# A change to a kernel

A Trainium2 kernel in raw Bass. Each change is traced through the code before it is run; then its result is given, and at the end why.

## The inputs

The reference program's inputs, by name, type and shape:

~~~text
x: float32 [8, 256, 512]
ctx_2048: float32 [8, 256, 512]
L0_attn_Wq: float32 [512, 2048]
L0_attn_Wk: float32 [512, 512]
L0_attn_Wv: float32 [512, 512]
L0_attn_Wo: float32 [2048, 512]
L0_attn_bo: float32 [512]
L0_xattn_ssm_kernel: float32 [32, 512]
L0_xattn_D: float32 [32]
L0_ffn_w_gate_up: float32 [4096, 512]
L0_ffn_w_proj: float32 [512, 2048]
~~~

## The kernel

This version passes the check below. Parts that the changes do not touch are left out, as marked.

~~~python
import itertools
from contextlib import ExitStack
import concourse.bass as bass
import numpy as np
from concourse import mybir
F32 = mybir.dt.float32
F16 = mybir.dt.float16
BF16 = mybir.dt.bfloat16
I32 = mybir.dt.int32
U16 = mybir.dt.uint16
ALU = mybir.AluOpType
ACT = mybir.ActivationFunctionType
AX_X = mybir.AxisListType.X
AX_XY = mybir.AxisListType.XY
ABSMAX = bass.bass_isa.ReduceOp.absmax
P = 128
B, S, D = 8, 256, 512
TT = S // P
DB = D // P
NH, NG, DH = 32, 8, 64
REP = NH // NG
# ... lines 22 to 31 left out
CB = NH * DH // P
CAUSAL = S + P
HM, HD = 32, 8
ND = HD // 2
NP = HD * ND + HD // 2
WRAP = HD + ND - 1
LB = D // P
HID = 4 * D
HB = HID // P
# ... lines 41 to 46 stand in the diff
P_BLOCKS = B
assert FIRST_GUT + (SHARES - 1) * GUT == 2 * HID // P and FIRST_PT // PT_OF_BLOCK + SHARES - 1 == P_BLOCKS
# ... lines 49 to 54 left out
SQ = 32
# ... lines 56 to 59 left out
BIAS_ROWS = 6
# ... lines 61 to 77 stand in the diff
    gu_t = w_gu[FIRST_GUT * P:, :].rearrange("(b i p) d -> b p i d", i=GUT, p=P)
    p_t = w_p.rearrange("(r p) (b d) -> b p r d", p=P, b=P_BLOCKS)
    guq_tiles = guq_d.rearrange("(i p) d -> p i d", p=P)
    guq_t = guq_d[FIRST_GUT * P:, :].rearrange("(b i p) d -> b p i d", i=GUT, p=P)
    pq_t = pq_d.rearrange("(r p) (b d) -> b p r d", p=P, b=P_BLOCKS)
    with ExitStack() as stack:
        def sem(name):
            return stack.enter_context(nc.semaphore(name))
        def sb_in(where):
            return lambda name, shape, dt=F32: where.enter_context(nc.sbuf_tensor(name, shape, dt))
        sb = sb_in(stack)
        bank = stack.enter_context(nc.psum_tensor("bank", [P, 8, 512], F32))
# ... lines 90 to 92 left out
        ln2_mv = sb("ln2_mv", [P, B * TT, 2])
        x2_mv = sb("x2_mv", [P, TT, 2])
        ln_var = sb("ln_var", [P, TT])
# ... lines 96 to 101 stand in the diff
            w_lo = sb1("w_lo", [P, DB, NH * DH + 2 * KV], F16)
            hT_halves = sb1("hT_halves", [P, 2 * DB, S], F16)
            xin = sb1("xin", [P, TT, D])
            parts = sb1("parts", [P, RING, 2, 2, S])
            ctx_hi = sb1("ctx_hi", [P, CB, S], F16)
            ctx_lo = sb1("ctx_lo", [P, CB, S], F16)
# ... lines 108 to 132 left out
            dcol = sb1("dcol", [HM, 1])
# ... lines 134 to 138 left out
        with ExitStack() as p2:
            sb2 = sb_in(p2)
            x2r = sb2("x2r", [P, B * TT, D])
            hbuf = sb2("hbuf", [P, 2 * TT, D])
            ln2_var = sb2("ln2_var", [P, B * TT])
# ... lines 144 to 150 stand in the diff
                qT = sb2a("qT", [P, LB, B, HM, WRAP])
                prod = sb2a("prod", [P, 2, LB * B, HD * HD])
                guT = sb2a("guT", [P, DB, 2 * HID], BF16)
                pT = sb2a("pT", [P, HB, D], BF16)
# ... lines 155 to 160 stand in the diff
                stage = hbuf[:, TT:, :].rearrange("p a d -> p (a d)").rearrange("p (l s) -> p l s", l=LB)
                hid = sb3("hid", [P, 2, HB, S])
                hn_hi = sb3("hn_hi", [P, HB, S], F16)
# ... lines 164 to 168 left out
                mean = sb3("mean", [P, S // SQ])
# ... lines 170 to 176 stand in the diff
                h3_halves = (even_halves, odd_halves)
                h3_hi, h3_lo = (even_hi, odd_halves[:, 0:DB]), (even_lo, odd_halves[:, DB:])
                tail_hi, tail_lo = [guT[:, k, :].bitcast(F16).rearrange("p (c s) -> p c s", c=HB) for k in range(2)]
# ... lines 180 to 195 left out
        sc_second = sc[:, :, REP * S:].rearrange("p n (h s) -> p n h s", h=REP)
# ... lines 197 to 203 stand in the diff
        w_by, w_ternary = wffn_parts[:, 0], wffn_parts[:, 1]
# ... lines 205 to 218 left out
        WEIGHTS = {
# ... lines 220 to 231 left out
        kern_in = sem("kern_in")
# ... lines 233 to 248 left out
        later_keys_lo_done = sem("later_keys_lo_done")
# ... lines 250 to 257 stand in the diff
        rstd_done = sem("rstd_done")
# ... lines 259 to 265 left out
        unit_turned = sem("unit_turned")
        unit_summed = sem("unit_summed")
# ... lines 268 to 295 left out
        quant_stored = sem("quant_stored")
        x2r_in = [sem(f"x2r_in{n}") for n in range(2)]
        tern_in = sem("tern_in")
        qT_free = sem("qT_free")
        qT_last_free = sem("qT_last_free")
        h2_done = sem("h2_done")
# ... lines 302 to 308 stand in the diff
        halved = sem("halved")
        mix_done = sem("mix_done")
# ... lines 311 to 318 left out
        x3_done = sem("x3_done")
# ... lines 320 to 342 left out
        FIRST_QUANT_STORES, QUANT_STORES = 16 * (1 + FIRST_PT), 16 * (1 + WQT - GUT)
# ... lines 344 to 356 left out
        TURN = 512
        GU_TURNS = 2 * HID // TURN
        TURNS = GU_TURNS + HID // TURN
        SC_BANKS, PV_BANKS, SUM_BANK, WO_BANKS = (0, 1, 2), (3, 6), 7, (4, 5)
# ... lines 361 to 382 left out
        block = stack.enter_context(nc.Block())
        @block.sync
        def _(sp):
# ... lines 386 to 407 left out
            def store_ffn(f):
                sp.wait_ge(quant_step, QUANT_STEPS * (f + 1))
                sp.dma_start(guq_t[f - 1], w_ternary[:, 0:GUT, :]).then_inc(quant_stored, 16)
                for half in range(PT_OF_BLOCK):
                    store_p_tile(f + 1, half, GUT + half)
# ... lines 413 to 415 left out
            def load_piece(n, dst, src):
                sp.dma_start(dst, src).then_inc(w_in[n], 16)
# ... lines 418 to 422 left out
            sp.dma_start(cos_s[:], rope_cos).then_inc(rope_in, 16)
            sp.dma_start(sin_s[:], rope_sin).then_inc(rope_in, 16)
            sp.dma_start(key_bias_s[bias_rows], key_bias).then_inc(key_bias_in, 16)
            load_piece(I_Q[1], wq_raw[:, 1], wq_t[:, :, q_cols[1]])
            load_piece(I_V, wv_raw, wv.rearrange("(k p) n -> p k n", p=P))
            for c in range(2, Q_PIECES):
# ... lines 429 to 435 stand in the diff
            load_x(1)
# ... lines 437 to 461 left out
            def place_early(b):
                place_units(b, range(EARLY))
            for n in range(2):
                store_unit(0, n)
# ... lines 466 to 474 stand in the diff
                    if c < O_PIECES - O_SHIFT:
# ... lines 476 to 478 left out
                    sp.dma_start(wo_raw[c], wo.rearrange("(k p) n -> p k n", p=P)[:, o_rows[c], :]).then_inc(wo_in[c], 16)
            sp.wait_ge(bias_done, Q_PIECES)
            load_residual(0)
# ... lines 482 to 491 stand in the diff
                load_residual(b)
# ... lines 493 to 496 left out
            def next_share(f):
                sp.wait_ge(quant_stored, QUANT_STORES * (f - 1) + FIRST_QUANT_STORES)
# ... lines 499 to 503 left out
                                           row_halves[:, i].rearrange("p v d -> p (v d)")).then_inc(hT_in, 16)
# ... lines 505 to 512 stand in the diff
            next_share(1)
            next_inputs(1)
            with sp.Fori(2, B - 2) as b:
# ... lines 516 to 522 left out
            store_ffn(B - 3)
# ... lines 524 to 533 stand in the diff
                tiles = slice(X2_LOADS[n].start, X2_LOADS[n].stop)
                rows = x2_d[tiles.start * P:tiles.stop * P]
                sp.dma_start(x2r[:, tiles, :], rows.rearrange("(n p) d -> p n d", p=P)).then_inc(x2r_in[n], 16)
# ... lines 537 to 549 stand in the diff
                    sp.dma_start_transpose(h3_halves[p][:, :, i * P:(i + 1) * P],
# ... lines 551 to 556 left out
            def store_rows(b):
                sp.wait_ge(y_done, TT * (b + 1))
                sp.dma_start(out_t[b], x2r[:, bass.ds(TT * b, TT), :]).then_inc(out_stored, 16)
            sp.wait_ge(tern_in, 16 * TURNS)
# ... lines 561 to 579 left out
        def _(pe):
# ... lines 581 to 736 left out
            def top(n):
                where, part = TOP_AT[n]
                square, ones = square_and_ones(n)
# ... lines 740 to 742 left out
                        pe.wait_ge(wscale_step, SCALE_STEPS * (n - 1) + 1)
# ... lines 744 to 750 stand in the diff
# ... lines 751 to 805 left out
            def convolve_some(n, batches, rows):
                p = n % 2
# ... lines 808 to 824 stand in the diff
# ... lines 825 to 828 left out
            convolve_some(1, slice(0, B), (3,)).then_inc(y_filled, 1)
            for h in range(2, AHEAD):
                pe.wait_ge(y_free, h - 1)
                convolve(h, h)
# ... lines 833 to 842 stand in the diff
                mm.then_inc(to_filled, 1)
# ... lines 844 to 847 left out
            def turn_h3_tile(b, i, to):
                pe.wait_ge(h3_done, TT * b + i + 1)
                for k in range(DB):
                    mm = pe.transpose(bank[:, to + i, k * P:(k + 1) * P], hbuf[:, i, k * P:(k + 1) * P], ident_s[:])
                mm.then_inc(t3_filled, 1)
# ... lines 853 to 855 left out
            def first_up():
                for i in range(TT):
                    pe.wait_ge(h3_lo_done, i + 1)
                    own = slice(i * P, (i + 1) * P)
                    for half in range(2):
                        for t in range(2):
                            dst = bank[:, 2 * half, t * S + own.start:t * S + own.stop]
                            col = half * HID + t * P
                            for k in range(DB):
                                pe.matmul(dst, guT[:, k, col:col + P], h3_hi[0][:, k, own], start=(k == 0), stop=False)
                                mm = pe.matmul(dst, guT[:, k, col:col + P], h3_lo[0][:, k, own], start=False, stop=(k == DB - 1))
# ... lines 867 to 887 left out
            def down(b, last=False, tail=False):
                hi, lo, to = (tail_hi, tail_lo, 6) if tail else (hn_hi, hn_lo, 4)
                for c in range(HB):
# ... lines 891 to 894 left out
                    for i in range(TT) if not tail or c < TAIL_BOTH else ():
                        pe.matmul(bank[:, to + i, :], hi[:, c, i * P:(i + 1) * P], pT[:, c, :], start=(c == 0), stop=False)
                        mm = pe.matmul(bank[:, to + i, :], lo[:, c, i * P:(i + 1) * P], pT[:, c, :], start=False,
# ... lines 898 to 900 left out
                for i in range(TT) if tail else ():
                    for c in range(TAIL_BOTH, HB):
                        pe.matmul(bank[:, to + i, :], hi[:, c, i * P:(i + 1) * P], pT[:, c, :], start=False, stop=False)
                        mm = pe.matmul(bank[:, to + i, :], lo[:, c, i * P:(i + 1) * P], pT[:, c, :], start=False,
                                       stop=(c == HB - 1))
                    mm.then_inc(down_filled, 1)
            def ffn(b, p, first=False, last=False, turned=True):
# ... lines 908 to 918 left out
# ... lines 919 to 925 stand in the diff
            turn_out_tile(0, FIRST_OUT)
            pe.wait_ge(first_mixed, 2)
            convolve_some(AHEAD - 1, slice(1, B), (3,))
# ... lines 929 to 932 left out
            convolve_some(AHEAD - 1, slice(1, B), (0,)).then_inc(y_filled, 1)
            turn_h3_tile(0, 1, FIRST_TURN3)
            pe.wait_ge(tern_in, 16 * TURNS)
# ... lines 936 to 945 left out
        def _(act):
# ... lines 947 to 973 left out
            def high_ctx(b, g, first):
# ... lines 975 to 977 left out
                act.activation(ctx_hi[:, 2 * g:2 * g + 2, :], ctx32[:, g % 2], ACT.Copy).then_inc(ctx_hi_done, 1)
# ... lines 979 to 991 left out
            def soften(b, g):
                s = sc[:, g % 3]
                act.wait_ge(sc_filled, NG * b + g + 1)
                act.activation(s.rearrange("p (n c) -> p n c", n=3), bank[:, 0:3, :], ACT.Tanh,
# ... lines 996 to 1001 stand in the diff
# ... lines 1002 to 1004 left out
                    if step < TT:
# ... lines 1006 to 1011 stand in the diff
                            act.activation(row_halves[:, i, 0], xin[:, i, :], ACT.Copy, scale=ACT_SCALE).then_inc(hT_hi_done, 1)
# ... lines 1013 to 1020 left out
                for n in range(EARLY):
# ... lines 1022 to 1027 stand in the diff
                act.copy(dst[:, :, :, 0:HD], src)
                act.copy(dst[:, :, :, HD:WRAP], src[:, :, :, 0:WRAP - HD]).then_inc(qT_free, 1)
            def last_batch():
                b = B - 1
                for step in range(STEPS):
                    if step == CUT_SLOT:
                        act.wait_ge(quant_step, QUANT_STEPS * (b - 1) + DIGITS)
                    if step < NG:
# ... lines 1036 to 1041 stand in the diff
                        high_ctx(b, step - 3, False)
                    if 2 <= step < 2 + LATE:
                        high_unit(b, EARLY + step - 2)
# ... lines 1045 to 1053 stand in the diff
                raw, hi, _ = WEIGHTS[n]
                act.wait_ge(w_in[n], 16)
                act.activation(hi, raw, ACT.Square, accum_out=wmax[:, n:n + 1]).then_inc(row_summed, 1)
                act.wait_ge(row_summed, n)
                act.activation(square_and_ones(n)[0], ident_s[:], ACT.Copy, scale=wmax[:, n:n + 1]).then_inc(row_squared, 1)
# ... lines 1059 to 1119 left out
            first_batch()
# ... lines 1121 to 1137 stand in the diff
            def split_out(b):
                for i in range(TT):
                    tokens = outT16[:, :, bass.ds(b, 1), i * (HM // TT):(i + 1) * (HM // TT)]
                    act.copy(out_planes[:, i],
                             tokens.rearrange("p l a h (r v) -> p v l (a h r)", v=2)).then_inc(planes_done, 1)
            def join_rows(b, i):
                act.wait_ge(planes_in, 16 * TT * (b - 1))
                act.wait_ge(x3_done, TT * (b - 1) + i + 1)
                act.copy(out_rows[:, i].bitcast(U16).rearrange("p (d v) -> p v d", v=2), token_planes[:, i]).then_inc(rows_done, 1)
            def high3(b, p, at=OUT):
                for i in range(TT):
                    act.wait_ge(t3_filled, TT * b + i + 1)
                    act.activation(h3_hi[p][:, :, i * P:(i + 1) * P], bank[:, at + i, :].rearrange("p (k s) -> p k s", k=DB),
                                   ACT.Copy, scale=ACT_SCALE).then_inc(h3_hi_done, 1)
            def square_of(b, p, n, first):
                act.wait_ge(hid_done, HB // 2 * b + n + 1)
# ... lines 1154 to 1203 left out
        def _(dve):
# ... lines 1205 to 1399 left out
            def standardise_x2(n):
# ... lines 1401 to 1407 left out
                if n >= 2 * TT:
# ... lines 1409 to 1417 stand in the diff
                        scale_digits(b - 1, 0)
# ... lines 1419 to 1427 left out
                    if 4 <= step < 6:
# ... lines 1429 to 1436 stand in the diff
                    statistics(x2r[:, n, :], i, (2 * B - 1) * TT + i, ln2_mv[:, n, :])
                for n in range(X2_EARLY, B * TT):
                    standardise_x2(n)
            def first_batch():
# ... lines 1441 to 1468 left out
                low_unit(0, 3)
# ... lines 1470 to 1478 stand in the diff
                rotate(0, 7, True)
# ... lines 1480 to 1532 left out
            def mix(h, p, first=False):
                dve.wait_ge(y_filled, h + 1)
                mix_behind(h, p, slice(0, LB * B))
                if not first:
                    dve.wait_ge(mix_done, h)
                mix_ahead(h, p, slice(0, LB * B)).then_inc(y_free, 1)
# ... lines 1539 to 1544 left out
            def mix_behind(h, p, b):
                y, q, slots = views(h, p, b)
                behind = ND * HD
# ... lines 1548 to 1553 left out
            def mix_ahead(h, p, b):
                y, q, slots = views(h, p, b)
                ahead = [[HD, ND], [1, HD]]
                return dve.tensor_tensor(windows(slots, 0, ahead), windows(y, 0, ahead), windows(q, 0, [[1, ND], [1, HD]]), ALU.mult)
            def gather(h, p, b=slice(0, LB * B), terms=ND):
                if terms == ND:
                    dve.wait_ge(halved, h + 1)
# ... lines 1561 to 1578 stand in the diff
                for i in range(TT):
                    residual_tile(b, i)
            def residual_of_rows(b):
# ... lines 1582 to 1588 stand in the diff
                for i in range(TT):
                    tok = x2r[:, bass.ds(TT * b + i, 1), :].rearrange("p a d -> p (a d)")
                    standardise(hbuf[:, i, :], tok, i, B + 3 + b, h3_done)
# ... lines 1592 to 1597 left out
            def gated(b, p, n):
                dve.wait_ge(silu_done, HB // 2 * b + n + 1)
                dve.scalar_tensor_tensor(hid[:, p, 2 * n:2 * n + 2, :].rearrange("p a s -> p (a s)"), bank[:, 2 + n % 2, :],
                                         1.0 / ACT_SCALE, silu[:, n % 2], ALU.mult, ALU.mult).then_inc(hid_done, 1)
            def mean_square(b, at=4):
                dve.wait_ge(sum_filled, b + 1)
                dve.transpose(sumT[:], bank[:, at, 0:S]).then_inc(sum_turned, 1)
# ... lines 1605 to 1692 left out
        def _(pool):
# ... lines 1694 to 1742 left out
                    add_parts(b + 1, n)
# ... lines 1744 to 1752 stand in the diff
                early, rest = slice(0, X2_EARLY), slice(X2_EARLY, B * TT)
                for step in range(STEPS):
                    if step >= 4:
                        low_ctx(b, step - 4)
                    if 1 <= step < NG + 1:
# ... lines 1758 to 1763 stand in the diff
                        pool.wait_ge(x2_mv_done, B - 1)
# ... lines 1765 to 1767 left out
# ... lines 1768 to 1780 stand in the diff
# ... lines 1781 to 1787 left out
                for step in range(2, STEPS):
                    if step == 6:
                        pool.wait_ge(w_rounded, 1)
# ... lines 1791 to 1798 stand in the diff
# ... lines 1799 to 1813 left out
            def halve(h, p):
                pool.wait_ge(y_free, h + 1)
# ... lines 1816 to 1833 stand in the diff
                wait_apart(pool, square_done, HB // 2 * b + n + 1)
                if n == 0:
                    pool.tensor_copy(sqsum[:, p], square[:, 0]).then_inc(sqsum_done, 1)
                else:
                    pool.wait_ge(sqsum_done, HB // 2 * b + n)
                    pool.tensor_tensor(sqsum[:, p], sqsum[:, p], square[:, n % 2], ALU.add).then_inc(sqsum_done, 1)
                if n == HB // 2 - 1:
                    pool.wait_ge(sqsum_done, HB // 2 * (b + 1))
                    pool.tensor_tensor(sqsum[:, p, 0:S], sqsum[:, p, 0:S], sqsum[:, p, S:], ALU.add).then_inc(sqsum_joined, 1)
            def inverse_rms(b):
                pool.wait_ge(mean_done, b + 1)
                pool.tensor_tensor(rms[:], mean[:], exponent[:].to_broadcast([P, S // SQ]), ALU.pow).then_inc(rms_done, 1)
# ... lines 1846 to 1864 left out
def shape_constants():
# ... lines 1866 to 1873 left out
    at = np.arange(S, dtype=np.float64) - S // 2
    slopes = np.array(SLOPES, dtype=np.float64)[:, None] * BIAS_SCALE * np.ones(S)
    query_bias = np.stack(pieces(slopes) + pieces(-slopes * at))
    key_bias = np.zeros((BIAS_ROWS, S), dtype=np.float16)
    key_bias[0:BIAS_ROWS // 2] = at
    key_bias[BIAS_ROWS // 2:BIAS_ROWS] = 1.0
    return cos, sin, key_bias, query_bias, np.eye(P, dtype=np.float32)
def kernel(x, ctx_2048, L0_attn_Wq, L0_attn_Wk, L0_attn_Wv, L0_attn_Wo, L0_attn_bo, L0_xattn_ssm_kernel, L0_xattn_D,
# ... lines 1882 to 1884 left out
    def by_units(w):
        return np.asarray(w).reshape(D, -1, REP, HALF, 2).transpose(0, 1, 4, 3, 2).reshape(D, -1)
    def by_halves(w):
        return np.asarray(w).reshape(NG, REP, 2, SQ, D).transpose(0, 2, 1, 3, 4).reshape(NH * DH, D)
    c = np.asarray(ctx_2048).reshape(B, HM, HD, LB, P).transpose(1, 4, 3, 0, 2)[:, ::-1]
# ... lines 1890 to 1896 stand in the diff
    arrays = {n: np.ascontiguousarray(a) for n, a in arrays.items()}
    nc = bacc.Bacc("TRN2", target_bir_lowering=False, num_devices=1, dynamic_dma_scratch_size=1024)
    aps = [nc.dram_tensor(n, a.shape, mybir.dt.from_np(a.dtype), kind="ExternalInput").ap() for n, a in arrays.items()]
# ... lines 1900 to 1903 left out
~~~

## The check

Each version is built for the chip and then run in the instruction-level simulator with its race detector on. The run must end, and the outputs must be finite and agree with the reference within bounds. A version can fail by a data race, a semaphore race, a deadlock, NaN or inf, wrong values, a read of memory that it has not written, or a refusal by the build. The simulator fills memory that was never written with NaN and refuses most reads of bytes that still belong to an earlier tile.

## Change 1, to the kernel above

~~~diff
--- before.py
+++ after.py
@@ -41,6 +41,7 @@
 GROUP = 64
 AHEAD = 4
 SHARES = B - 1
+CONV_GAP = 4 * (LB * B * HM * WRAP + 2 * LB * B * HD * HD) + 2 * (DB * 2 * HID + HB * D)
 WQT = 7
 GUT, FIRST_GUT = 5, 2
 FIRST_PT, PT_OF_BLOCK = 4, 2
@@ -61,17 +62,25 @@
 W_FLOOR = 2.0 ** -3
 ROOT_BIAS = 2.0 ** 64
 SCALES = 2 + Q_PIECES + 1
+CHUNKS = B
+KV_TOP, T_TOP = 2.0 ** 14, 2.0 ** 13
+TOP_FLOOR = 2.0 ** -30
+C_STEPS = 9
+TOPS_CLEARED, ONES_OF_WO, PAD_CLEARED = 4, 5, 6
+KERNEL_ADDED, KERNEL_SQUARED, KERNEL_HI, KERNEL_LO = 1, 2, 3, 4
 SCALE_STEPS = 5
 CAP = 30.0
 SLOPES = [float(np.float32(2.0) ** np.float32(-(h + 1) * 8.0 / NH)) for h in range(NH)]
-def decoder_layer(nc, x, ctx_pairs, wq, wk, wv, wo, bo, kern, dcoef, w_gu, w_p, rope_cos, rope_sin, key_bias, query_bias,
+def decoder_layer(nc, x, ctx, ctx_pairs, wq, wk, wv, wo, bo, kern, dcoef, w_gu, w_p, rope_cos, rope_sin, key_bias, query_bias,
                   ident, out):
     x2_d = nc.dram_tensor("x2_scratch", (B * S, D), F32).ap()
     halves_d = nc.dram_tensor("unit_halves", (UNITS, 4, HALF, REP, S), F16).ap()
-    kpad_d = nc.dram_tensor("kernel_padded", (HM, P + D), F32).ap()
+    kpad_d = nc.dram_tensor("kernel_padded", (HM, 2, P + D), F16).ap()
+    tops_d = nc.dram_tensor("top_squares", (P, 2), F32).ap()
     guq_d = nc.dram_tensor("gate_up_ternary", (2 * HID, D), BF16).ap()
     pq_d = nc.dram_tensor("proj_ternary", (D, HID), BF16).ap()
     x_t = x.rearrange("b (i p) d -> b p i d", p=P)
+    ctx_t = ctx.rearrange("b s d -> (b s d)").rearrange("(c p n) -> c p n", p=P, n=TT * D)
     x2_t = x2_d.rearrange("(b i p) d -> b p i d", i=TT, p=P)
     out_t = out.rearrange("b (i p) d -> b p i d", p=P)
     gu_tiles = w_gu.rearrange("(i p) d -> p i d", p=P)
@@ -96,6 +105,10 @@
         ln_rstd = sb("ln_rstd", [P, TT])
         first_silu = sb("first_silu", [P, 1])
         exponent = sb("exponent", [P, 1])
+        conv_scales = sb("conv_scales", [P, CHUNKS + 11])
+        ctx_squares, rest = conv_scales[:, 0:CHUNKS], conv_scales[:, CHUNKS:]
+        tops, c_top, c_root, c_inverse = [rest[:, 2 * n:2 * n + 2] for n in range(4)]
+        kv_scale, t_scale, y_undo = [rest[:, n:n + 1] for n in range(8, 11)]
         with ExitStack() as p1:
             sb1 = sb_in(p1)
             w_hi = sb1("w_hi", [P, DB, NH * DH + 2 * KV], F16)
@@ -144,7 +157,7 @@
             ln2_rstd = sb2("ln2_rstd", [P, B * TT])
             kv = sb2("kv", [P, 2, LB * B, NP])
             cpair = sb2("cpair", [P, AHEAD, LB * B, WRAP])
-            toep = sb2("toep", [P, AHEAD, D])
+            toep = sb2("toep", [P, AHEAD, 2, D], F16)
             outT = sb2("outT", [P, LB, B, HM, HD])
             with ExitStack() as p2a:
                 sb2a = sb_in(p2a)
@@ -155,6 +168,10 @@
                 out_planes = sb2a("out_planes", [P, TT, 2, LB, P], U16)
                 token_planes = sb2a("token_planes", [P, TT, 2, D], U16)
                 out_rows = sb2a("out_rows", [P, TT, D])
+            with ExitStack() as pc:
+                sbc = sb_in(pc)
+                sbc("conv_gap", [P, CONV_GAP // 4])
+                kvh = sbc("kvh", [P, 2, 2, LB * B, NP], F16)
             with ExitStack() as p3:
                 sb3 = sb_in(p3)
                 outT16 = outT[:].bitcast(U16)
@@ -170,7 +187,7 @@
                 rms = sb3("rms", [P, S // SQ])
                 rmsT = sb3("rmsT", [P, S])
                 ones = sb3("ones", [P, P])
-                square = toep[:, 0:2, :]
+                square = toep[:].rearrange("p a v d -> p (a v d)").bitcast(F32)[:, 0:2 * D].rearrange("p (a d) -> p a d", a=2)
                 pairs = cpair[:].rearrange("p a c n -> p (a c n)").bitcast(F16)
                 even_hi, even_lo = [pairs[:, v * DB * S:(v + 1) * DB * S].rearrange("p (k s) -> p k s", k=DB) for v in range(2)]
                 even_halves = pairs[:, 0:2 * DB * S].rearrange("p (k s) -> p k s", k=2 * DB)
@@ -197,7 +214,11 @@
         bias_rows = slice(2 * HALF, 2 * HALF + BIAS_ROWS)
         biased = slice(0, 2 * HALF + BIAS_ROWS)
         key_bias_s = xres[:, 0, 0:S // 2].bitcast(F16)
-        kpad = ctx_lo[0:HM, CB // 2:].rearrange("p c s -> p (c s)").bitcast(F32)[:, 0:P + D]
+        kern_raw, kern_junk = xin[0:HM, 0, :], xin[0:HM, 1, :]
+        kern_halves = xin[0:HM, 1, :].bitcast(F16).rearrange("p (v d) -> p v d", v=2)
+        tops_all = xin[:, 1, 0:2 * P]
+        cleared = xin[:, 1, 2 * P:3 * P]
+        pad_zeros = cleared[HM:2 * HM].bitcast(F16).rearrange("p (v n) -> p v n", v=2)
         early_squares = ctx_hi[:, CB // 2:].rearrange("p c s -> p (c s)").bitcast(F32).rearrange("p (n c) -> p n c", c=P)
         wo_square, wo_ones = wffn[:, 0, 0:P], wffn[:, 0, P:2 * P]
         wffn_parts = wffn[:].rearrange("p t n -> p (t n)").bitcast(BF16).rearrange("p (v t n) -> p v t n", v=2, t=WQT)
@@ -250,8 +271,11 @@
         wo_hi_done = sem("wo_hi_done")
         wo_lo_done = sem("wo_lo_done")
         undo_done = sem("undo_done")
-        kpad_step = sem("kpad_step")
-        kpad_stored = sem("kpad_stored")
+        ctx_in = sem("ctx_in")
+        ctx_squared = sem("ctx_squared")
+        scale_step = sem("scale_step")
+        scales_moved = sem("scales_moved")
+        kernel_step = sem("kernel_step")
         fills = sem("fills")
         ln_step = sem("ln_step")
         var_done = sem("var_done")
@@ -302,7 +326,12 @@
         t2_filled = sem("t2_filled")
         qT_done = sem("qT_done")
         toep_in = [sem(f"toep_in{p}") for p in range(AHEAD)]
+        cpair_in = [sem(f"cpair_in{p}") for p in range(AHEAD)]
         kv_ready = sem("kv_ready")
+        kv_squared = sem("kv_squared")
+        kv_hi_done = sem("kv_hi_done")
+        kv_lo_done = sem("kv_lo_done")
+        terms_added = sem("terms_added")
         y_filled = sem("y_filled")
         y_first_filled = sem("y_first_filled")
         y_free = sem("y_free")
@@ -429,7 +458,6 @@
                 load_piece(I_Q[c], wq_raw[:, c], wq_t[:, :, q_cols[c]])
             sp.dma_start(q_high[bias_rows], query_bias).then_inc(bias_in, 16)
             sp.dma_start(bo_s[:], bo.partition_broadcast(P)).then_inc(bo_in, 16)
-            sp.dma_start(kpad[:, P:P + D], kern).then_inc(kern_in, 16)
             sp.dma_start(dcol[:], dcoef.rearrange("(h a) -> h a", a=1)).then_inc(kern_in, 16)
             load_first_ffn()
             sp.wait_ge(t_filled, TT)
@@ -466,9 +494,6 @@
             for n in range(2):
                 place_unit(0, n)
             for n in range(2, UNITS):
-                if n == 8:
-                    sp.wait_ge(kpad_step, 2)
-                    sp.dma_start(kpad_d, kpad).then_inc(kpad_stored, 16)
                 store_unit(0, n)
                 place_unit(0, n)
                 for c in WO_BEHIND_UNIT.get(n, ()):
@@ -482,10 +507,15 @@
             sp.wait_ge(t_filled, 2 * TT)
             load_x(2)
             place_early(1)
-            def load_head(h, p):
-                src = bass.AP(kpad_d.tensor, h * (P + D) + 1, [[1, P], [1, D]])
-                sp.dma_start(toep[:, p, :], src).then_inc(toep_in[p], 16)
-                sp.dma_start(cpair[:, p], ctx_pairs[h]).then_inc(toep_in[p], 16)
+            def load_toep(h, p):
+                src = bass.AP(kpad_d.tensor, h * 2 * (P + D) + 1, [[1, P], [P + D, 2], [1, D]])
+                sp.dma_start(toep[:, p], src).then_inc(toep_in[p], 16)
+            def load_pairs(h, p):
+                sp.dma_start(cpair[:, p], ctx_pairs[h]).then_inc(cpair_in[p], 16)
+            def load_ctx(c):
+                if not isinstance(c, int) or c:
+                    sp.wait_ge(ctx_squared, c)
+                sp.dma_start(xin[:].rearrange("p i d -> p (i d)"), ctx_t[c]).then_inc(ctx_in, 16)
             def next_residual(b, seen):
                 sp.wait_ge(x2_stored, 16 * b)
                 sp.wait_ge(ln_step, seen)
@@ -505,8 +535,10 @@
             def next_inputs(b):
                 next_residual(b, 4 * TT * b + 2 * TT)
                 turn_rows(b + 1)
+                load_ctx(b - 1)
+                place_early(b + 1)
+                sp.wait_ge(ctx_squared, b)
                 load_x(b + 2)
-                place_early(b + 1)
             store_x2(0)
             late_units(1)
             store_first_ffn()
@@ -524,10 +556,15 @@
             next_share(B - 2)
             next_residual(B - 2, 4 * TT * (B - 2) + 2 * TT)
             turn_rows(B - 1)
+            load_ctx(B - 3)
             place_early(B - 1)
+            load_ctx(B - 2)
             store_x2(B - 2)
+            load_ctx(B - 1)
             place_units(B - 1, range(EARLY, EARLY + 1))
             next_residual(B - 1, 4 * TT * (B - 1) + 2 * TT)
+            sp.wait_ge(ctx_squared, CHUNKS)
+            sp.dma_start(kern_raw, kern).then_inc(kern_in, 16)
             for n in range(EARLY + 1, UNITS):
                 place_units(B - 1, range(n, n + 1))
             def load_x2(n):
@@ -537,13 +574,49 @@
             sp.wait_ge(unit_filled, UNITS * B)
             for n in range(2):
                 load_x2(n)
+            store_ffn(SHARES - 1)
+            sp.wait_ge(scale_step, 1)
+            sp.wait_ge(kernel_step, KERNEL_SQUARED)
+            sp.dma_start(tops_d, tops).then_inc(scales_moved, 16)
+            sp.wait_ge(scales_moved, 16)
+            sp.dma_start(tops_all, tops_d.rearrange("q v -> (q v)").partition_broadcast(P)).then_inc(scales_moved, 16)
+            sp.wait_ge(scales_moved, 32)
+            sp.wait_ge(fills, PAD_CLEARED)
+            sp.dma_start(kpad_d[:, :, 0:P], pad_zeros).then_inc(scales_moved, 16)
+            sp.wait_ge(kernel_step, KERNEL_LO)
+            sp.dma_start(kpad_d[:, :, P:P + D], kern_halves).then_inc(scales_moved, 16)
+            for h in range(2):
+                load_pairs(h, h)
+            sp.wait_ge(scales_moved, 64)
+            for h in range(2, AHEAD):
+                load_pairs(h, h)
             for h in range(AHEAD):
-                load_head(h, h)
-            store_ffn(SHARES - 1)
-            with sp.Fori(0, HM // AHEAD - 1) as n:
-                for p in range(AHEAD):
-                    sp.wait_ge(y_filled, AHEAD * n + p + 1)
-                    load_head(AHEAD * n + p + AHEAD, p)
+                load_toep(h, h)
+            for h in range(AHEAD, AHEAD + 2):
+                sp.wait_ge(kv_ready, h - AHEAD + 1)
+                sp.wait_ge(kv_squared, h - AHEAD + 1)
+                load_pairs(h, h - AHEAD)
+            def turn_weights(n):
+                if n:
+                    sp.wait_ge(tern_in, 16 * n)
+                if n < GU_TURNS:
+                    rows = slice(n * TURN, (n + 1) * TURN)
+                    sp.dma_start_transpose(guT[:, :, rows], guq_d[rows]).then_inc(tern_in, 16)
+                else:
+                    cols = slice((n - GU_TURNS) * TURN, (n - GU_TURNS + 1) * TURN)
+                    sp.dma_start_transpose(pT[:, cols.start // P:cols.stop // P, :], pq_d[:, cols]).then_inc(tern_in, 16)
+            def follow(n, h, last=False):
+                sp.wait_ge(y_filled, h + 1)
+                load_toep(h + AHEAD, n)
+                if not last:
+                    sp.wait_ge(kv_ready, h + 3)
+                    sp.wait_ge(kv_squared, h + 3)
+                    load_pairs(h + AHEAD + 2, (n + 2) % AHEAD)
+            sp.wait_ge(quant_stored, QUANT_STORES * (SHARES - 1) + FIRST_QUANT_STORES)
+            for h in range(HM - AHEAD):
+                follow(h % AHEAD, h, h >= HM - AHEAD - 2)
+                if h % 2 == 0 and h // 2 < TURNS:
+                    turn_weights(h // 2)
             def turn_halves(b, p):
                 for i in range(TT):
                     wait_apart(sp, h3_lo_done, TT * b + i + 1)
@@ -744,7 +817,7 @@
                 else:
                     pe.wait_ge(squared, 1 if n == I_K else 2)
                 if n == I_O:
-                    pe.wait_ge(fills, 4)
+                    pe.wait_ge(fills, ONES_OF_WO)
                 pe.matmul(bank[:, where, part * P:(part + 1) * P], ones, square, start=True, stop=True).then_inc(top_filled, 1)
             def first_batch():
                 pe.wait_ge(fills, 3)
@@ -808,17 +881,21 @@
                 for l in rows:
                     dst = bank[:, 4 * p + l, :].rearrange("p (b c) -> p b c", c=HD * HD)[:, batches, 0:NP]
                     for m in range(l + 1):
-                        d = l - m
-                        mm = pe.matmul(dst, toep[:, n, d * P:(d + 1) * P], kv[:, p, m * B + batches.start:m * B + batches.stop, :],
-                                       start=(m == 0), stop=(m == l))
+                        block = slice((l - m) * P, (l - m + 1) * P)
+                        hi, lo = [kvh[:, p, v, m * B + batches.start:m * B + batches.stop, :] for v in range(2)]
+                        pe.matmul(dst, toep[:, n, 0, block], hi, start=(m == 0), stop=False)
+                        pe.matmul(dst, toep[:, n, 0, block], lo, start=False, stop=False)
+                        mm = pe.matmul(dst, toep[:, n, 1, block], hi, start=False, stop=(m == l))
                 return mm
-            def convolve(h, n):
-                pe.wait_ge(kv_ready, h + 1)
+            def convolve(h, n, q=0):
+                pe.wait_ge(toep_in[n], 16 * (q + 1))
+                pe.wait_ge(kv_lo_done, h + 1)
                 convolve_some(n, slice(0, B), range(LB)).then_inc(y_filled, 1)
             pe.wait_ge(qT_free, X2_EARLY)
             pe.wait_ge(pv_free, NG * B)
             convolve(0, 0)
-            pe.wait_ge(kv_ready, 2)
+            pe.wait_ge(toep_in[1], 16)
+            pe.wait_ge(kv_lo_done, 2)
             pe.wait_ge(wo_undone, TT * B)
             convolve_some(1, slice(0, B), (0, 1))
             for n in range(X2_EARLY, B * TT):
@@ -833,10 +910,10 @@
             with pe.Fori(1, HM // AHEAD - 1) as q:
                 for n in range(AHEAD):
                     pe.wait_ge(y_free, AHEAD * q + n - 1)
-                    convolve(AHEAD * q + n, n)
+                    convolve(AHEAD * q + n, n, q)
             for n in range(AHEAD - 1):
                 pe.wait_ge(y_free, HM - AHEAD + n - 1)
-                convolve(HM - AHEAD + n, n)
+                convolve(HM - AHEAD + n, n, HM // AHEAD - 1)
             def turn_out_tile(i, to):
                 for k in range(LB):
                     mm = pe.transpose(bank[:, to + i, k * P:(k + 1) * P], stage[:, k, i * P:(i + 1) * P], ident_s[:])
@@ -919,7 +996,8 @@
                 if not first:
                     down(b - 1, last)
             pe.wait_ge(y_free, HM - 2)
-            pe.wait_ge(kv_ready, HM)
+            pe.wait_ge(toep_in[AHEAD - 1], 16 * (HM // AHEAD))
+            pe.wait_ge(kv_lo_done, HM)
             convolve_some(AHEAD - 1, slice(0, 1), range(LB)).then_inc(y_first_filled, 1)
             pe.wait_ge(y_free, HM - 1)
             pe.wait_ge(first_staged, 1)
@@ -996,6 +1074,16 @@
                                scale=cap_scale[:, g // 2:g // 2 + 1]).then_inc(tanh_done, 1)
                 act.wait_ge(tanh_done, NG * b + g + 1)
                 act.activation(s, s, ACT.Exp, scale=CAP).then_inc(exp_done, 1)
+            def square_ctx(c):
+                act.wait_ge(ctx_in, 16 * (c + 1))
+                act.activation(xin[:], xin[:], ACT.Square, accum_out=ctx_squares[:, bass.ds(c, 1)]).then_inc(ctx_squared, 1)
+            def square_kernel():
+                act.wait_ge(kernel_step, KERNEL_ADDED)
+                act.wait_ge(fills, PAD_CLEARED)
+                act.activation(kern_junk, kern_raw, ACT.Square, accum_out=tops[0:HM, 1:2]).then_inc(kernel_step, 1)
+            def high_kernel():
+                act.wait_ge(scale_step, C_STEPS)
+                act.activation(kern_halves[:, 0], kern_raw, ACT.Copy, scale=t_scale[0:HM]).then_inc(kernel_step, 1)
             def attend(b):
                 for step in range(STEPS):
                     if step == CUT_SLOT:
@@ -1006,6 +1094,8 @@
                         take_values(b, step)
                     if step >= 3:
                         high_ctx(b, step - 3, False)
+                    if step == NG + 1:
+                        square_ctx(b - 1)
                     if step == 7:
                         for i in range(TT):
                             act.wait_ge(ln_done, TT * (b + 1) + i + 1)
@@ -1022,6 +1112,17 @@
                     high_unit(b + 1, n)
                     if 1 <= n < 3:
                         spread(b, gscale, w_by, THRESHOLDS, HALVES[n - 1])
+            def square_kv(h, n, q=0, behind=False):
+                act.wait_ge(cpair_in[n], 16 * (q + 1))
+                if behind:
+                    act.wait_ge(kv_lo_done, h - 1)
+                act.activation(kv[:, n % 2, :, 0:HD], cpair[:, n, :, 0:HD], ACT.Square).then_inc(kv_squared, 1)
+            def high_kv(h, p, behind=False):
+                act.wait_ge(kv_ready, h + 1)
+                act.wait_ge(kv_squared, h + 1)
+                if behind:
+                    act.wait_ge(y_filled, h - 1)
+                act.activation(kvh[:, p, 0], kv[:, p], ACT.Copy, scale=kv_scale).then_inc(kv_hi_done, 1)
             def take_x2(n):
                 act.wait_ge(t2_filled, n + 1)
                 src, dst = turned_x2(n)
@@ -1036,6 +1137,14 @@
                         soften(b, step)
                     if step < TT:
                         take_values(b, step)
+                    if step == 0:
+                        square_ctx(b - 1)
+                    if step == 2:
+                        square_ctx(b)
+                    if step == 5:
+                        square_kernel()
+                    if step == NG:
+                        high_kernel()
                     for n in X2_BEHIND_OUTPUT.get(step - WO_AFTER, ()):
                         take_x2(n)
                     if step >= 3:
@@ -1045,9 +1154,13 @@
                     for n in X2_BEHIND_VALUES.get(step - 2, ()):
                         take_x2(n)
                 high_ctx(b, NG - 1, False)
+                square_kv(0, 0)
+                square_kv(1, 1)
                 for g in range(STEPS - WO_AFTER, NG):
                     for n in X2_BEHIND_OUTPUT.get(g, ()):
                         take_x2(n)
+                    if g >= NG - 2:
+                        high_kv(g - (NG - 2), g % 2)
                 for n in range(X2_EARLY, LAST_X2):
                     take_x2(n)
             def sum_rows(n):
@@ -1121,17 +1234,18 @@
             with act.Fori(1, B - 1) as b:
                 attend(b)
             last_batch()
-            act.wait_ge(quant_stored, QUANT_STORES * (SHARES - 1) + FIRST_QUANT_STORES)
-            for n in range(TURNS):
-                act.wait_ge(y_filled, n * (HM // TURNS) + 2)
-                if n:
-                    act.wait_ge(tern_in, 16 * n)
-                if n < GU_TURNS:
-                    rows = slice(n * TURN, (n + 1) * TURN)
-                    act.dma_start_transpose(guT[:, :, rows], guq_d[rows]).then_inc(tern_in, 16)
-                else:
-                    cols = slice((n - GU_TURNS) * TURN, (n - GU_TURNS + 1) * TURN)
-                    act.dma_start_transpose(pT[:, cols.start // P:cols.stop // P, :], pq_d[:, cols]).then_inc(tern_in, 16)
+            square_kv(2, 2, behind=True)
+            def prepare_kv(h, n, q, last=False):
+                high_kv(h, n % 2, True)
+                if not last:
+                    square_kv(h + 1, (n + 1) % AHEAD, q + (n + 1) // AHEAD, True)
+            for n in range(2, AHEAD):
+                prepare_kv(n, n, 0)
+            with act.Fori(1, HM // AHEAD - 1) as q:
+                for n in range(AHEAD):
+                    prepare_kv(AHEAD * q + n, n, q)
+            for n in range(AHEAD):
+                prepare_kv(HM - AHEAD + n, n, HM // AHEAD - 1, n == AHEAD - 1)
             def stage_out(b):
                 act.copy(stage.rearrange("p l (h r) -> p l h r", r=HD),
                          outT[:, :, bass.ds(b, 1), :, :].rearrange("p l a h r -> p l (a h) r")).then_inc(staged, 1)
@@ -1409,9 +1523,46 @@
                     dve.wait_ge(t2_filled, n - 2 * TT + 1)
                 dve.tensor_scalar(hbuf[:, n % (2 * TT), :], x2r[:, n, :], ln2_mv[:, n, 0:1], ln2_rstd[:, n:n + 1],
                                   ALU.subtract, ALU.mult).then_inc(h2_done, 1)
+            def add_skip():
+                dve.wait_ge(kern_in, 32)
+                dve.tensor_tensor(kern_raw[:, 0:1], kern_raw[:, 0:1], dcol[:], ALU.add).then_inc(kernel_step, 1)
+                dve.wait_ge(ctx_squared, CHUNKS)
+                dve.wait_ge(fills, TOPS_CLEARED)
+                dve.tensor_reduce(tops[:, 0:1], ctx_squares, AX_X, ALU.max).then_inc(scale_step, 1)
+            def find_conv_scales():
+                dve.wait_ge(scales_moved, 32)
+                dve.tensor_reduce(c_top, tops_all.rearrange("p (q v) -> p v q", v=2), AX_X, ALU.max).then_inc(scale_step, 1)
+                dve.wait_ge(scale_step, 2)
+                dve.tensor_scalar(c_root.bitcast(I32), c_top.bitcast(I32), 1, 0x7F800000,
+                                  ALU.logical_shift_right, ALU.bitwise_and).then_inc(scale_step, 1)
+                dve.wait_ge(scale_step, 3)
+                dve.tensor_scalar(c_root, c_root, ROOT_BIAS, TOP_FLOOR, ALU.mult, ALU.max).then_inc(scale_step, 1)
+                dve.wait_ge(scale_step, 4)
+                dve.reciprocal(c_inverse, c_root).then_inc(scale_step, 1)
+                dve.tensor_scalar(y_undo, c_root[:, 0:1], c_root[:, 0:1], 1.0 / (KV_TOP * T_TOP), ALU.mult, ALU.mult
+                                  ).then_inc(scale_step, 1)
+                dve.wait_ge(scale_step, 6)
+                dve.tensor_scalar(t_scale, c_inverse[:, 1:2], T_TOP, None, ALU.mult).then_inc(scale_step, 1)
+                dve.tensor_scalar(kv_scale, c_inverse[:, 0:1], c_inverse[:, 0:1], KV_TOP, ALU.mult, ALU.mult
+                                  ).then_inc(scale_step, 1)
+                dve.tensor_scalar(y_undo, y_undo, c_root[:, 1:2], None, ALU.mult).then_inc(scale_step, 1)
+            def low_kernel():
+                dve.wait_ge(kernel_step, KERNEL_HI)
+                dve.scalar_tensor_tensor(kern_halves[:, 1], kern_raw, t_scale[0:HM], kern_halves[:, 0], ALU.mult, ALU.subtract
+                                         ).then_inc(kernel_step, 1)
+            def low_kv(h, p):
+                dve.wait_ge(kv_hi_done, h + 1)
+                dve.scalar_tensor_tensor(kvh[:, p, 1], kv[:, p], kv_scale, kvh[:, p, 0], ALU.mult, ALU.subtract
+                                         ).then_inc(kv_lo_done, 1)
             def last_batch():
                 b = B - 1
                 for step in range(STEPS):
+                    if step == 4:
+                        add_skip()
+                    if step == 7:
+                        find_conv_scales()
+                    if step == NG + 1:
+                        low_kernel()
                     if step == 0:
                         find_below(b - 1)
                     if step == 1:
@@ -1429,8 +1580,10 @@
                         scale_digits(b - 1, step - 3)
                     for n in X2_BEHIND_NORMALISE.get(step - 2, ()):
                         standardise_x2(n)
+                low_kv(0, 0)
                 for i in range(TT):
                     output(b, i, x2r[:, X2_EARLY + i, :])
+                low_kv(1, 1)
                 for i in range(TT):
                     dve.wait_ge(x2_ready, TT * b + i + 1)
                     n = X2_EARLY + i
@@ -1470,9 +1623,6 @@
                 lay_bias(1)
                 rotate(0, 5, True)
                 low_unit(0, 4)
-                dve.memset(kpad[:, 0:P], 0.0).then_inc(kpad_step, 1)
-                dve.wait_ge(kern_in, 32)
-                dve.tensor_tensor(kpad[:, P:P + 1], kpad[:, P:P + 1], dcol[:], ALU.add).then_inc(kpad_step, 1)
                 low_weight(I_Q[3])
                 low_unit(0, 5)
                 rotate(0, 6, True)
@@ -1561,18 +1711,32 @@
                 slots = views(h, p, b)[2]
                 out = outT[:, :, :, bass.ds(h, 1), :].rearrange("p l b a r -> p (l b) (a r)")[:, b]
                 return dve.tensor_reduce(out, windows(slots, 0, [[1, HD], [HD, terms]]), AX_X, ALU.add)
+            def add_terms(h, p):
+                dve.wait_ge(halved, h + 1)
+                slots, half = prod[:, p], ND * HD // 2
+                dve.tensor_tensor(slots[:, :, 0:half], slots[:, :, 0:half], slots[:, :, half:2 * half], ALU.add).then_inc(terms_added, 1)
+                dve.wait_ge(terms_added, h + 1)
+                out = outT[:, :, :, bass.ds(h, 1), :].rearrange("p l b a r -> p (l b) (a r)")
+                dve.tensor_tensor(out, slots[:, :, 0:HD], slots[:, :, HD:2 * HD], ALU.add).then_inc(mix_done, 1)
             mix(0, 0, first=True)
+            low_kv(2, 0)
             mix(1, 1, first=True)
-            gather(0, 0).then_inc(mix_done, 1)
-            with dve.Fori(1, HM // 2 - 1) as hp:
+            low_kv(3, 1)
+            add_terms(0, 0)
+            with dve.Fori(1, HM // 2 - 2) as hp:
                 for p in range(2):
                     mix(2 * hp + p, p)
-                    gather(2 * hp + p - 1, 1 - p).then_inc(mix_done, 1)
+                    low_kv(2 * hp + p + 2, p)
+                    add_terms(2 * hp + p - 1, 1 - p)
+            for h in range(HM - 4, HM - 2):
+                mix(h, h % 2)
+                low_kv(h + 2, h % 2)
+                add_terms(h - 1, (h - 1) % 2)
             mix(HM - 2, 0)
             def residual_tile(b, i, at=OUT):
                 tok = x2r[:, bass.ds(TT * b + i, 1), :].rearrange("p a d -> p (a d)")
                 dve.wait_ge(to_filled, TT * b + i + 1)
-                dve.tensor_tensor(tok, bank[:, at + i, :], tok, ALU.add).then_inc(x3_done, 1)
+                dve.scalar_tensor_tensor(tok, bank[:, at + i, :], y_undo, tok, ALU.mult, ALU.add).then_inc(x3_done, 1)
                 wait_apart(dve, x3_done, TT * b + i + 1)
                 statistics(tok, i, 2 * B * TT + TT * b + i, ln_mv[:, i, :])
             def residual(b):
@@ -1582,7 +1746,7 @@
                 for i in range(TT):
                     tok = x2r[:, bass.ds(TT * b + i, 1), :].rearrange("p a d -> p (a d)")
                     dve.wait_ge(rows_done, TT * (b - 2) + i + 1)
-                    dve.tensor_tensor(tok, out_rows[:, i], tok, ALU.add).then_inc(x3_done, 1)
+                    dve.scalar_tensor_tensor(tok, out_rows[:, i], y_undo, tok, ALU.mult, ALU.add).then_inc(x3_done, 1)
                     wait_apart(dve, x3_done, TT * b + i + 1)
                     statistics(tok, i, 2 * B * TT + TT * b + i, ln_mv[:, i, :])
             def residual_standardised(b):
@@ -1744,9 +1908,9 @@
             def products(n):
                 p = n % 2
                 c = cpair[:, n]
-                ahead = bass.AP(c.tensor, c.offset, [c.ap[0], [WRAP, LB * B], [1, ND], [1, HD]])
-                here = c[:, :, 0:HD].unsqueeze(2).to_broadcast([P, LB * B, ND, HD])
-                pool.tensor_tensor(kv[:, p, :, 0:ND * HD].rearrange("p c (n r) -> p c n r", r=HD), here, ahead, ALU.mult)
+                ahead = bass.AP(c.tensor, c.offset + 1, [c.ap[0], [WRAP, LB * B], [1, ND - 1], [1, HD]])
+                here = c[:, :, 0:HD].unsqueeze(2).to_broadcast([P, LB * B, ND - 1, HD])
+                pool.tensor_tensor(kv[:, p, :, HD:ND * HD].rearrange("p c (n r) -> p c n r", r=HD), here, ahead, ALU.mult)
                 pool.tensor_tensor(kv[:, p, :, ND * HD:NP], c[:, :, 0:ND], c[:, :, ND:HD], ALU.mult).then_inc(kv_ready, 1)
             def last_batch():
                 b = B - 1
@@ -1758,6 +1922,9 @@
                         add_keys(b, step - 1)
                     if 2 <= step < 2 + LATE:
                         add_parts(b, EARLY + step - 2)
+                    if step == 4:
+                        pool.wait_ge(ctx_squared, CHUNKS)
+                        pool.memset(cleared, 0.0).then_inc(fills, 1)
                     if step == 6:
                         keep_x2(b - 1, 4 * TT * b + 2 * TT)
                         pool.wait_ge(unit_filled, UNITS * B)
@@ -1768,13 +1935,14 @@
                 for g in range(STEPS - 4, NG):
                     low_ctx(b, g)
                 for n in range(NG + 4 - STEPS):
-                    pool.wait_ge(toep_in[n], 32)
+                    pool.wait_ge(cpair_in[n], 16)
                     products(n)
                 deviation(B + 1, 4 * (B * TT), ln2_mv, ln2_var, ln2_rstd, rest)
             def first_batch():
                 pool.memset(exponent[:], -0.5).then_inc(fills, 1)
                 pool.memset(early_squares[:, SCALES], 1.0).then_inc(fills, 1)
                 pool.memset(sum_ones[:], 1.0).then_inc(fills, 1)
+                pool.memset(tops, 0.0).then_inc(fills, 1)
                 pool.wait_ge(fills, 3)
                 deviation(0)
                 for n in range(4):
@@ -1791,8 +1959,6 @@
                         pool.memset(wo_ones, 1.0).then_inc(fills, 1)
                     if step == 3:
                         add_parts(0, 8)
-                    if step == NG:
-                        pool.wait_ge(kpad_stored, 16)
                     if step >= 4:
                         low_ctx(0, step - 4)
                     if step == 4:
@@ -1816,18 +1982,21 @@
                 slots = prod[:, p]
                 pool.tensor_tensor(slots[:, :, 0:ND * HD], slots[:, :, 0:ND * HD], slots[:, :, ND * HD:], ALU.add
                                    ).then_inc(halved, 1)
-            pool.wait_ge(h2_done, B * TT)
-            for n in range(2, AHEAD):
-                pool.wait_ge(toep_in[n], 32)
-                pool.wait_ge(y_filled, n - 1)
+            def prepare_kv(h, n, q=0):
+                pool.wait_ge(cpair_in[n], 16 * (q + 1))
+                pool.wait_ge(kv_lo_done, h - 1)
                 products(n)
-                halve(n - 2, n % 2)
-            with pool.Fori(1, HM // AHEAD) as q:
+            prepare_kv(2, 2)
+            prepare_kv(3, 3)
+            halve(0, 0)
+            with pool.Fori(1, HM // AHEAD - 1) as q:
                 for n in range(AHEAD):
-                    pool.wait_ge(toep_in[n], 32 * (q + 1))
-                    pool.wait_ge(y_filled, AHEAD * q + n - 1)
-                    products(n)
-                    halve(AHEAD * q + n - 2, n % 2)
+                    prepare_kv(AHEAD * q + n, n, q)
+                    halve(AHEAD * q + n - 3, (n + 1) % 2)
+            for n in range(AHEAD):
+                prepare_kv(HM - AHEAD + n, n, HM // AHEAD - 1)
+                halve(HM - AHEAD + n - 3, (n + 1) % 2)
+            halve(HM - 3, 1)
             pool.wait_ge(first_mixed, 3)
             halve(HM - 2, 0)
             def accumulate(b, p, n):
@@ -1890,7 +2059,7 @@
     c = np.concatenate([c, c[..., 0:WRAP - HD]], axis=-1).reshape(HM, P, LB * B, WRAP)
     cos, sin, key_bias, query_bias, ident = shape_constants()
     arrays = {
-        "x": x, "ctx_pairs": c, "wq": by_units(L0_attn_Wq), "wk": by_units(L0_attn_Wk), "wv": L0_attn_Wv, "wo": by_halves(L0_attn_Wo),
+        "x": x, "ctx": ctx_2048, "ctx_pairs": c, "wq": by_units(L0_attn_Wq), "wk": by_units(L0_attn_Wk), "wv": L0_attn_Wv, "wo": by_halves(L0_attn_Wo),
         "bo": L0_attn_bo, "kern": L0_xattn_ssm_kernel, "dcoef": L0_xattn_D, "w_gu": L0_ffn_w_gate_up, "w_p": L0_ffn_w_proj,
         "rope_cos": cos, "rope_sin": sin, "key_bias": key_bias, "query_bias": query_bias, "ident": ident,
     }
~~~

### Trace

1. Hunks in order.
- CONV_GAP, step constants and the `ctx` argument are added. `kpad_d` becomes fp16 `(HM, 2, 640)`; `tops_d` and `conv_scales` are new.
- `toep` becomes `[P, 4, 2, 512]` F16. `kvh` sits behind `conv_gap`. `square` gets a new view.
- `xin` gains views (`kern_raw`, `kern_halves`, `tops_all`, `cleared`).
- New semaphores include `cpair_in`, `kv_squared`, `kv_hi_done`, `kv_lo_done`, `scale_step`, `scales_moved` and `kernel_step`.
- SP: ctx chunks pass through `xin`, then the top-squares round trip, `follow`, and the weight transposes moved from ACT.
- PE: three fp16 matmuls per block. ACT: `square_ctx`, `square_kv`, `high_kv`. DVE: scales, `low_kv`, `add_terms`, `y_undo`. Pool: fewer products, new waits. The last hunk passes `ctx`.

2. Space. The gap is 4*(11264+4096) + 2*(16384+8192) = 61440+49152 = 110592 bytes, exactly qT+prod+guT+pT. `kvh` is 2*2*32*36*2 = 9216 bytes, while `out_planes`, `token_planes` and `out_rows` behind the same point take 12288. The p2 peak does not grow, and `toep` stays 8192. The always-live addition, `conv_scales`, is 76 bytes.

3. Does `kvh` meet live data? Its neighbours guT and pT end before it. `out_planes` is written from `outT`, whose heads need the last `y_filled`, hence the last read of `kvh`. Against p1, the tail tensors are left out, so whether one is still read when `high_kv(0)` writes cannot be settled.

4. `xin` overlap in p2. In p1, w_hi and w_lo end at 49152, hT_halves at 53248, and xin is 53248..57344. In p2, cpair starts at 32768+8192+128+9216 = 50304, with slots of 1408 bytes. Slots 0 and 1 end at 53120, below xin; slots 2 and 3 and toep overlap it. SP loads pairs 0 and 1 before `wait_ge(scales_moved, 64)` and the others after. The value 64 is all four DMAs, the last issued after KERNEL_LO, so kernel reads and stores are over. This closes exactly.

5. Chunks through `xin`. `next_inputs(1)` loads c=0, b=2..5 load 1..4, and the tail loads 5, 6 and 7. ACT squares `b - 1` in batches 1..6 (0..5), then 6 and 7 in the last batch. `load_x(b + 2)` waits `ctx_squared >= b`. SP issues `load_ctx(b - 1)` before `place_early(b + 1)`, whose high units come after ACT's step 9, so no cycle forms. In the last batch `load_ctx(7)` waits for 7, met at ACT step 0; kern waits for 8, met at step 2. The left-out `turn_rows` must cover the last read of x.

6. `fills`: exponent 1, squares 2, sum_ones 3, tops 4, wo_ones 5, cleared 6. These match TOPS_CLEARED, ONES_OF_WO and PAD_CLEARED. The pad uses partitions 32..63; `kern_junk` covers 0..31, so it leaves the pad zero. `tops_all` columns 0..255 miss the cleared ones.

7. Scale chain. SP waits `scale_step` 1 and `kernel_step` 2, stores tops, waits 16, broadcasts, waits 32. The third DMA follows that wait, so DVE's wait on 32 means both transfers. DVE counts 2, 3, 4, 5 (inverse), 6 (undo), 7, 8, 9 = C_STEPS. Each same-engine read has a wait, as the Trainium skill's VectorE page requires: 6 covers both reciprocal and `y_undo`.
Cycle? DVE step 7 needs SP past `store_ffn(SHARES - 1)` = share 6, needing 7*QUANT_STEPS. The printed digits run at steps 1, 4 and 5 for `b - 1` = 6, before step 7. The remaining quant lines are left out.

8. Range. The shifted exponent gives a power-of-two root with top/root below sqrt(2). Products are below 2*2^14 = 32768 and kernel values below 1.42*2^13, both under the fp16 maximum. `y_undo` = root_c^2 * root_t / 2^27 inverts both scales, and both residual forms multiply by it. Finite, and correct in scale.

9. Products. Offset +1 with 3 rows of 8 reads up to index 10 < WRAP = 11; squares fill 0..7 on ACT, rows 8..31 and 32..35 on Pool. `kvh` is fully written from `kv`, with both `kv_ready` and `kv_squared` waited. Toep source: h*1280 + 1 + 127 + 511 stays within 640 of its half, with half stride 640. The pieces hi*hi, hi*lo and lo*hi form one start/stop group per bank slice, 288 columns at most.

10. Slots and waits. `kv[p]` for head h: Pool and ACT wait `kv_lo_done >= h-1`, i.e. head h-2 consumed. `kvh[p]`: `y_filled >= h-1`, i.e. head h-2 convolved. cpair for head h+4 waits `kv_ready` and `kv_squared` of h+1. `follow` at h=0 loads toep 4 and pair 6; at h=25 pair 31; at h=26 and 27 toep only, up to 31. Convolution waits 16*(q+1), the last 16*8.

11. Progress. DVE: mix0, low2, mix1, low3, add0, mix2, low4, add1. Pool: prepare2, prepare3, halve0, prepare4, halve1. Prepare4 needs kv_lo_done 3 (low2), halve1 needs mix1. Middle: convolve(h) needs mix(h-2) and low(h), consecutive on DVE. End: the loop reaches heads 2..27, then 28 and 29, with lows to 31; Pool halves 25..28, then 29, then 30. `mix` waits `mix_done` h while the printed gathers give h-1; the former code had the same count and passes, so a left-out increment supplies one, and `add_terms` increments once per head as before.

12. `add_terms`: 0..15 plus 16..31, then 8 plus 8, waited by `terms_added`. The sum equals the four-term reduction.

13. Transposes on SP: h even to 22 gives 12 = TURNS, each waiting for the former. The first may start at `y_filled` 1 where the old one needed 2. Does it hit live p1 bytes? `follow` also waits `kv_ready` 3, behind Pool's `deviation(B + 1, 4*B*TT)`, which by its argument needs the last statistics and so the last output. `kv_squared` 3 lies behind ACT's last batch. Closed.

14. The tail of the last batch: `low_kv(0, 0)` needs ACT `high_kv(0)` at g=6, which requires `range(STEPS - WO_AFTER, NG)` to contain 6 and 7. The constants are left out; STEPS = 10 follows from two products there. DVE has finished its normalising by then, so nothing printed cycles.

15. Weighing. No certain fault was found. The riskiest new access is the early write of `kvh` over the unseen p1 tail; the cpair/toep writes over `xin` close at `sp.wait_ge(scales_moved, 64)`. The forecast is a pass, with a data race as the main alternative.

Verdict before the run: it passes the check (chance of passing: 72 in 100).

### Result

The version passed the check. It also gave the right result on a Trainium2 chip.

## Why change 1 passed

A near version failed with a data race:

~~~text
RaceCondition: Serialization hazard (Pool instruction with Q7 core 2 writing SBUF partitions 32-47 then Pool instruction with Q7 core 0 writing SBUF partitions 32-47): the earlier instruction is Pool instruction #341 and engine Pool is only synchronized with Pool instructions through #338 when the current instruction issues; two Q7 cores both reading, or both writing, the same 16 SBUF partitions at the same time can corrupt data and hang the Pool engine (seen on trn2 hardware). Make the Pool engine wait for the earlier instruction's completion before it issues the current one.
Earlier instruction:
[cut]
~~~

From that version to this one:

~~~diff
--- before.py
+++ after.py
@@ -218,5 +218,6 @@
         kern_halves = xin[0:HM, 1, :].bitcast(F16).rearrange("p (v d) -> p v d", v=2)
         tops_all = xin[:, 1, 0:2 * P]
-        pad_zeros = xin[HM:2 * HM, 1, 2 * P:3 * P].bitcast(F16).rearrange("p (v n) -> p v n", v=2)
+        cleared = xin[:, 1, 2 * P:3 * P]
+        pad_zeros = cleared[HM:2 * HM].bitcast(F16).rearrange("p (v n) -> p v n", v=2)
         early_squares = ctx_hi[:, CB // 2:].rearrange("p c s -> p (c s)").bitcast(F32).rearrange("p (n c) -> p n c", c=P)
         wo_square, wo_ones = wffn[:, 0, 0:P], wffn[:, 0, P:2 * P]
@@ -1079,5 +1080,5 @@
             def square_kernel():
                 act.wait_ge(kernel_step, KERNEL_ADDED)
-                act.wait_ge(fills, TOPS_CLEARED)
+                act.wait_ge(fills, PAD_CLEARED)
                 act.activation(kern_junk, kern_raw, ACT.Square, accum_out=tops[0:HM, 1:2]).then_inc(kernel_step, 1)
             def high_kernel():
@@ -1924,5 +1925,5 @@
                     if step == 4:
                         pool.wait_ge(ctx_squared, CHUNKS)
-                        pool.memset(pad_zeros, 0.0).then_inc(fills, 1)
+                        pool.memset(cleared, 0.0).then_inc(fills, 1)
                     if step == 6:
                         keep_x2(b - 1, 4 * TT * b + 2 * TT)
~~~

The place likeliest to break was the Pool clear for the kernel padding. The near version issued `pool.memset(pad_zeros, 0.0)` on `xin[HM:2 * HM, ...]`, partitions 32 to 63. Its operand starts at 32, so Q7 core 0 writes partitions 32-47. The message names an earlier Pool instruction, #341, whose core 2 writes 32-47; its operand therefore starts at 0. Pool was synchronised only through #338, so both cores could write these 16 partitions at once. Which printed line is #341 is not shown.

The deciding rule comes from the message. The Trainium skill's GPSIMD page adds that consecutive Pool instructions are no barrier between cores. `pool.wait_ge(ctx_squared, CHUNKS)` waits for ACT, and likely not for that Pool instruction.

This version clears `cleared = xin[:, 1, 2 * P:3 * P]`, all 128 partitions from start 0. Core 2 then serves 32-47 in both instructions, and no two cores meet. SP still stores only rows 32 to 63 through `pad_zeros`.

The wider memset also covers partitions 0 to 31 of columns 256 to 383, which `kern_junk` and `kern_halves` use. `act.wait_ge(fills, PAD_CLEARED)` orders it before the square, and the halves follow through `kernel_step` and `scale_step`. Without that raised wait a write-write race is likely; not run.

The trace in hindsight. The forecast was right, but no step found the deciding hazard. Step 6 came nearest: it matched `fills` to 6 and described the pad, yet never asked which Q7 core serves partitions 32 to 47, nor noted that `cleared` also overlaps `kern_junk` on partitions 0 to 31.

Step 8 is false in "top/root below sqrt(2)": `c_top` is a maximum of sums of squares, so the bound is on its square root over `c_root`. Its limits 32768 and 1.42*2^13 still follow.

Steps 3, 5, 7, 11 and 14 rested partly on left-out lines: the p1 tail, `turn_rows`, the quant lines, the extra `mix_done` increment, `WO_AFTER`. The pass settles for the simulator that no race on `kvh` and no deadlock arises there.

To carry over. When a change adds a Pool instruction on a partition sub-range, count its Q7 cores from the operand's start partition and compare them with earlier Pool instructions not yet waited for. If the range is widened to start at 0, check that the added partitions are ordered against their other users.
